# A change to a kernel

A Trainium2 kernel in raw Bass. Each change is traced through the code before it is run; then its result is given, and at the end why.

## The inputs

From the reference program:

~~~python
kernel_name = 'mk_xattn_ffn_d2_seqx_r4_553c8e'
~~~

The reference program's inputs, by name, type and shape:

~~~text
x: float32 [4, 512, 512]
ctx_2048: float32 [4, 512, 512]
mask_Bx1xS2_ff0: float32 [4, 1, 512]
L0_ffn_gate_w: float32 [64, 512]
L0_ffn_w_gate: float32 [64, 512, 352]
L0_ffn_w_up: float32 [64, 512, 352]
L0_ffn_w_down: float32 [64, 352, 512]
L0_ffn_sw_gate: float32 [512, 704]
L0_ffn_sw_up: float32 [512, 704]
L0_ffn_sw_down: float32 [704, 512]
L1_xattn_Wh: float32 [4, 128, 128]
L1_xattn_wg_w: float32 [512, 512]
L1_xattn_wo_w: float32 [512, 512]
L1_xattn_gn_gamma: float32 [512]
L1_xattn_gn_beta: float32 [512]
L1_ffn_router_w: float32 [16, 512]
L1_ffn_e_bias: float32 [16]
L1_ffn_gate_up_proj: float32 [16, 384, 512]
L1_ffn_down_proj: float32 [16, 512, 192]
L1_ffn_shared_gate_w: float32 [192, 512]
L1_ffn_shared_up_w: float32 [192, 512]
L1_ffn_shared_down_w: float32 [512, 192]
~~~

## The kernel

This version passes the check below. Parts that the changes do not touch are left out, as marked.

~~~python
import numpy as np
import concourse.bass as bass
from concourse import mybir
from contextlib import ExitStack
F32 = mybir.dt.float32
BF16 = mybir.dt.bfloat16
I32 = mybir.dt.int32
U32 = mybir.dt.uint32
ALU = mybir.AluOpType
ACT = mybir.ActivationFunctionType
AX = mybir.AxisListType
P = 128
B = 4
S = 512
D = 512
T = B * S
NT = T // P
KC = D // P
TB = S // P
# ... lines 20 to 28 left out
NH, HD = 4, 128
N_TILES0 = E0 * CAP // P
N_TILES1 = T * K1 // P + E1
AHEAD = 2
UNIT = 2 * P
UNITS = T // UNIT
# ... lines 35 to 40 left out
def chunks(width):
    return [(c, min(P, width - c)) for c in range(0, width, P)]
class Chain:
    def __init__(self, eng, sem):
        self.eng, self.sem, self.n = eng, sem, 0
    def __call__(self, ins):
        ins.then_inc(self.sem, 1)
        self.n += 1
        self.eng.wait_ge(self.sem, self.n)
class Program:
    def __init__(self, nc, dram, ctx):
        self.nc, self.dram, self.ctx, self.sems = nc, dram, ctx, []
        self.bank = [ctx.enter_context(nc.psum_tensor(f"bank{i}", [P, 512], F32)) for i in range(8)]
        self.x = self.sb(ctx, "x_res", [P, NT, D])
        self.xnT = None
        self.const = self.sb(ctx, "const", [P, C_ALL])
        self.up = self.sb(ctx, "up", [P, P], BF16)
        self.ones = self.sb(ctx, "ones", [P, P], BF16)
        self.tile_expert = self.sb(ctx, "tile_expert", [P, N_TILES1], I32)
        self.tile_begin = self.sb(ctx, "tile_begin", [P, N_TILES1], I32)
        self.ident = self.const[:, C_ID:C_ID + P]
    def sb(self, ctx, name, shape, dt=F32):
        return ctx.enter_context(self.nc.sbuf_tensor(name, shape, dt))
    def hold_xnT(self, ctx, name):
        self.xnT = self.sb(ctx, name, [P, KC, T])
    def sem(self, name):
        self.sems.append(self.nc.alloc_semaphore(name=name))
        return self.sems[-1]
    def clear_semaphores(self):
        self.nc.clear_and_free_semaphores(self.sems)
        self.nc.all_engine_barrier()
        self.sems = []
def rsqrt_steps(nc, link, out, var, sd, tmp):
    link(nc.vector.reciprocal(out, sd))
    link(nc.vector.tensor_tensor(tmp, out, out, ALU.mult))
    link(nc.vector.tensor_tensor(tmp, tmp, var, ALU.mult))
    link(nc.vector.tensor_scalar(tmp, tmp, -0.5, 1.5, ALU.mult, ALU.add))
    link(nc.vector.tensor_tensor(out, out, tmp, ALU.mult))
def cross_attention(pg):
    nc, x, bank = pg.nc, pg.x, pg.bank
    with ExitStack() as ctx:
        def sb(name, shape, dt=F32):
            return pg.sb(ctx, "xa_" + name, shape, dt)
        c = sb("context", [P, NT, S])
        xh = sb("normed", [P, NT, D])
        mask = sb("mask", [P, B, S])
        qx = sb("qx", [P, 2, TB, D], BF16)
        qc = sb("qc", [P, NT, S], BF16)
        qxT = sb("qxT", [P, 2, KC, P], BF16)
        t = sb("t", [P, 2, TB * D])
# ... lines 91 to 96 stand in the diff
        sd = sb("sd", [P, NT])
        rs = sb("rs", [P, NT])
        tmp = sb("tmp", [P, NT])
        am = sb("am", [P, 2, B])
        amp = sb("amp", [P, 2])
        amax = sb("amax", [P, 2])
        scale = sb("scale", [P, 2])
        undo = sb("undo", [P, 2])
        both = sb("both", [P, 1])
        const_in = pg.sem("xa_const_in")
# ... lines 107 to 112 stand in the diff
        normed = pg.sem("xa_normed")
        masked = pg.sem("xa_masked")
        row_max = pg.sem("xa_row_max")
        all_max = pg.sem("xa_all_max")
        scale_ready = pg.sem("xa_scale_ready")
        scaled = pg.sem("xa_scaled")
        quantised = pg.sem("xa_quantised")
        quantised_b = pg.sem("xa_quantised_b")
# ... lines 121 to 126 stand in the diff
        copied = pg.sem("xa_copied")
        product = pg.sem("xa_product")
        added = pg.sem("xa_added")
        listed = pg.sem("xa_listed")
        zeroed = pg.sem("xa_zeroed")
        zeros = sb("zeros", [P, D])
        bankb = [bank[i][:, :].bitcast(BF16)[:, 0:KC * P].rearrange("p (k t) -> p k t", k=KC) for i in (0, 1)]
        with nc.Block() as block:
            @block.sync
            def _(sp):
                sp.dma_start(pg.const[:], pg.dram["const"]).then_inc(const_in, 16)
                for b in range(B):
                    sp.dma_start(x[:, TB * b:TB * b + TB, :],
                                 pg.dram["x"][b].rearrange("(n p) d -> p n d", p=P)).then_inc(x_in[b], 16)
                for b in range(B):
                    sp.dma_start(c[:, TB * b:TB * b + TB, :],
                                 pg.dram["context"][b].rearrange("(n p) d -> p n d", p=P)).then_inc(c_in[b], 16)
# ... lines 144 to 149 stand in the diff
                sp.wait_ge(listed, 32 + 16 * NT)
            @block.gpsimd
            def _(pool):
                nc.gpsimd.memset(zeros[:], 0.0).then_inc(zeroed, 1)
                pool.wait_ge(row_max, 1)
                nc.gpsimd.partition_all_reduce(amax[:], amp[:], P, bass.bass_isa.ReduceOp.max).then_inc(all_max, 1)
                pool.wait_ge(mask_in, 16)
                pool.wait_ge(normed, NT)
                for b in range(B):
                    for i, dst in ((2 * b, flat(qc, b)), (2 * b + 1, qx[:, b % 2].rearrange("p n d -> p (n d)"))):
                        pool.wait_ge(lifted, i + 1)
                        if i % 2 and b >= 2:
                            pool.wait_ge(turned, TB * (b - 1))
                        nc.gpsimd.tensor_tensor(dst[:, HALF:], t[:, i % 2, HALF:], m[:, i % 2, HALF:],
                                                ALU.subtract).then_inc(lowered, 1)
                        pool.wait_ge(lowered, i + 1)
                        nc.gpsimd.tensor_scalar(dst[:, HALF:], dst[:, HALF:], FP8_MAX, -FP8_MAX, ALU.min,
                                                ALU.max).then_inc(quantised_b, 1)
                    for n in range(TB * b, TB * b + TB):
                        nc.gpsimd.tensor_tensor(x[:, n, :], x[:, n, :], mask[:, n // TB, :], ALU.add).then_inc(masked, 1)
            @block.scalar
            def _(act):
                def copies(b):
                    for n in range(TB * b, TB * b + TB):
                        act.wait_ge(turned, n + 1)
                        if n >= 2:
                            act.wait_ge(product, n - 1)
                        nc.scalar.copy(qxT[:, n % 2], bankb[n % 2]).then_inc(copied, 1)
                for b in range(B):
# ... lines 179 to 195 stand in the diff
            @block.vector
            def _(v):
                link = Chain(v, dve)
                v.wait_ge(const_in, 16)
                nc.vector.tensor_copy(pg.up[:], pg.const[:, C_UP:C_UP + P])
                nc.vector.memset(pg.ones[:], 1.0)
                link(nc.vector.tensor_copy(identb[:], pg.ident))
                for b in range(B):
                    tiles = range(TB * b, TB * b + TB)
                    four = slice(TB * b, TB * b + TB)
                    v.wait_ge(x_in[b], 16)
                    for n in tiles:
                        last = nc.vector.bn_stats(stats[:, n, :], x[:, n, :])
                    link(last)
                    for n in tiles:
                        last = nc.vector.bn_aggr(mv[:, n, :], stats[:, n, :])
                    link(last)
                    link(nc.vector.tensor_scalar(var[:, four], mv[:, four, 1], LN_EPS, None, ALU.add))
                    nc.vector.tensor_copy(tmp[:, four], var[:, four]).then_inc(var_ready, 1)
                    v.wait_ge(sd_ready, b + 1)
                    rsqrt_steps(nc, link, rs[:, four], var[:, four], sd[:, four], tmp[:, four])
                    for n in tiles:
                        nc.vector.tensor_scalar(xh[:, n, :], x[:, n, :], mv[:, n, 0:1], rs[:, n:n + 1],
                                                ALU.subtract, ALU.mult).then_inc(normed, 1)
                    v.wait_ge(normed, TB * b + TB)
                    nc.vector.tensor_reduce(am[:, 0, b:b + 1], xh[:, four, :], AX.XY, ALU.max,
                                            apply_absolute_value=True)
                for b in range(B):
                    v.wait_ge(c_in[b], 16)
                    last = nc.vector.tensor_reduce(am[:, 1, b:b + 1], c[:, TB * b:TB * b + TB, :], AX.XY, ALU.max,
                                                   apply_absolute_value=True)
                link(last)
                nc.vector.tensor_reduce(amp[:], am[:], AX.X, ALU.max).then_inc(row_max, 1)
                v.wait_ge(all_max, 1)
                link(nc.vector.tensor_scalar(undo[:], amax[:], 1e-12, None, ALU.max))
                link(nc.vector.reciprocal(scale[:], undo[:]))
                link(nc.vector.tensor_scalar(scale[:], scale[:], FP8_MAX, None, ALU.mult))
                link(nc.vector.reciprocal(undo[:], scale[:]))
                link(nc.vector.tensor_tensor(both[:], undo[:, 0:1], undo[:, 1:2], ALU.mult))
                nc.vector.tensor_copy(tmp[:, 0:1], both[:]).then_inc(scale_ready, 1)
                def quantise(i, dst):
                    v.wait_ge(scaled, i + 1)
                    if i >= 2:
                        v.wait_ge(quantised_b, i - 1)
                    bits = tb[:, i % 2, :].bitcast(mybir.dt.uint16)
                    link(nc.vector.tensor_scalar(m[:, i % 2].bitcast(mybir.dt.uint16), bits, EXPONENT_BITS, None,
                                                 ALU.bitwise_and))
                    link(nc.vector.tensor_scalar(m[:, i % 2], m[:, i % 2], MIN_NORMAL, SNAP, ALU.max, ALU.mult))
                    nc.vector.tensor_tensor(t[:, i % 2, :], t[:, i % 2, :], m[:, i % 2], ALU.add).then_inc(lifted, 1)
                    v.wait_ge(lifted, i + 1)
                    link(nc.vector.tensor_tensor(dst[:, 0:HALF], t[:, i % 2, 0:HALF], m[:, i % 2, 0:HALF],
                                                 ALU.subtract))
                    nc.vector.tensor_scalar(dst[:, 0:HALF], dst[:, 0:HALF], FP8_MAX, -FP8_MAX, ALU.min,
                                            ALU.max).then_inc(quantised, 1)
                def add(n):
                    v.wait_ge(product, n + 1)
                    v.wait_ge(masked, n + 1)
                    nc.vector.scalar_tensor_tensor(out=x[:, n, :], in0=bank[2 + n % 2][:], scalar=both[:, 0:1],
                                                   in1=x[:, n, :], op0=ALU.mult, op1=ALU.add).then_inc(added, 1)
                for b in range(B):
                    four = slice(TB * b, TB * b + TB)
                    quantise(2 * b, qc[:, four, :].rearrange("p n d -> p (n d)"))
                    if b >= 2:
                        v.wait_ge(turned, TB * (b - 1))
                    quantise(2 * b + 1, qx[:, b % 2].rearrange("p n d -> p (n d)"))
                    if b >= 1:
                        for n in range(TB * b - TB, TB * b):
                            add(n)
                for n in range(NT - TB, NT):
# ... lines 265 to 270 stand in the diff
                        pe.wait_ge(quantised_b, n // TB * 2 + 2)
                    if n >= 2:
                        pe.wait_ge(copied, n - 1)
                    for k in range(KC):
                        last = nc.tensor.transpose(bankb[n % 2][:, k, :], qx[:, n // TB % 2, n % TB, k * P:(k + 1) * P],
                                                   identb[:])
                    last.then_inc(turned, 1)
                def multiply(n):
                    pe.wait_ge(copied, n + 1)
                    if n >= 2:
                        pe.wait_ge(added, n - 1)
                    for k in range(KC):
# ... lines 283 to 291 stand in the diff
                multiply(NT - 1)
def layernorm(pg, name, rows=None, routed=None, preload=None):
    nc, x, bank = pg.nc, pg.x, pg.bank
    with ExitStack() as ctx:
        xh = pg.sb(ctx, name + "_normed", [P, 4, D])
        y = pg.sb(ctx, name + "_routed", [P, 2, TB, D]) if routed is not None else None
        stats = pg.sb(ctx, name + "_stats", [P, TB, 6])
        mv = pg.sb(ctx, name + "_mv", [P, NT, 2])
        var = pg.sb(ctx, name + "_var", [P, NT])
        sd = pg.sb(ctx, name + "_sd", [P, NT])
        rs = pg.sb(ctx, name + "_rs", [P, NT])
        tmp = pg.sb(ctx, name + "_tmp", [P, NT])
        dve = pg.sem(name + "_dve")
        fetched = [pg.sem(f"{name}_fetched{b}") for b in range(B)]
        summed = pg.sem(name + "_summed")
        var_ready = pg.sem(name + "_var_ready")
        sd_ready = pg.sem(name + "_sd_ready")
        normed = pg.sem(name + "_normed")
        turned = pg.sem(name + "_turned")
        copied = pg.sem(name + "_copied")
        stored = [pg.sem(f"{name}_stored{i}") for i in range(4)]
        with nc.Block() as block:
            if routed is not None:
                @block.gpsimd
                def _(pool):
                    for n in range(NT):
                        b = n // TB
                        pool.wait_ge(fetched[b], 16)
                        nc.gpsimd.tensor_tensor(x[:, n, :], x[:, n, :], y[:, b % 2, n % TB, :], ALU.add
                                                ).then_inc(summed, 1)
            @block.vector
            def _(v):
                link = Chain(v, dve)
                for b in range(B):
                    four = slice(TB * b, TB * b + TB)
                    for n in range(TB):
                        if routed is not None:
                            v.wait_ge(summed, TB * b + n + 1)
                        last = nc.vector.bn_stats(stats[:, n, :], x[:, TB * b + n, :])
                    link(last)
                    for n in range(TB):
                        last = nc.vector.bn_aggr(mv[:, TB * b + n, :], stats[:, n, :])
                    link(last)
                    link(nc.vector.tensor_scalar(var[:, four], mv[:, four, 1], LN_EPS, None, ALU.add))
                    nc.vector.tensor_copy(tmp[:, four], var[:, four]).then_inc(var_ready, 1)
                    v.wait_ge(sd_ready, b + 1)
                    rsqrt_steps(nc, link, rs[:, four], var[:, four], sd[:, four], tmp[:, four])
                    for n in range(TB * b, TB * b + TB):
                        if n >= 4:
                            v.wait_ge(turned, n - 3)
# ... lines 342 to 346 left out
            def _(act):
                for b in range(B):
# ... lines 349 to 351 left out
                    for n in range(TB * b, TB * b + TB):
                        act.wait_ge(turned, n + 1)
                        nc.scalar.copy(pg.xnT[:, :, n * P:(n + 1) * P],
# ... lines 355 to 366 left out
            def _(sp):
                if routed is not None:
                    for b in range(B):
                        if b >= 2:
                            sp.wait_ge(summed, TB * (b - 1))
                        sp.dma_start(y[:, b % 2], routed[b * S:(b + 1) * S, :].rearrange("(n p) d -> p n d", p=P)
# ... lines 373 to 381 left out
class Shared:
    def __init__(self, pg, ctx, layer):
        self.pg, self.nc, self.layer = pg, pg.nc, layer
# ... lines 385 to 402 left out
    def tensor(self, pe, u, piece, xT, xT_in, arrived):
        nc, bank, n = self.nc, self.pg.bank, self.n
        if piece < n:
# ... lines 406 to 408 left out
            elif c == 1:
# ... lines 410 to 435 left out
        nc, bank, x = self.nc, self.pg.bank, self.pg.x
# ... lines 437 to 448 left out
def route0(pg, experts, shared):
    nc, x, bank, dram = pg.nc, pg.x, pg.bank, pg.dram
    E, K = E0, K0
    KEPT = UNITS0 * UNIT // P
    with ExitStack() as ctx:
        def sb(n, shape, dt=F32):
            return pg.sb(ctx, "r0_" + n, shape, dt)
        xnT = sb("xnT", [P, KC, (KEPT + TB) * P])
# ... lines 457 to 469 left out
        at = sb("at", [P, TB, 8])
# ... lines 471 to 475 left out
        before = sb("before", [P, TB + 1, E], BF16)
# ... lines 477 to 500 left out
        with nc.Block() as block:
            @block.sync
            def _(sp):
                sp.dma_start(router[:], dram["router0"]).then_inc(router_in, 16)
                shared.load(sp)
                for b in range(B):
# ... lines 507 to 509 left out
                    for n in range(TB * b, TB * b + TB, 2):
                        if n >= KEPT:
                            sp.wait_ge(copied, n + 2)
                            sp.dma_start(dram["turned_rows"][n // 2], xnT[:, :, column(n):column(n) + UNIT]
# ... lines 514 to 532 left out
            def _(pe):
# ... lines 534 to 541 left out
                def choose(n):
                    pe.wait_ge(copied, n + 1)
                    at = half(n // TB).start + n % TB * E
                    for k in range(KC):
                        last = nc.tensor.matmul(bank[2][:, at:at + E], xnT[:, k, column(n):column(n) + P],
# ... lines 547 to 565 left out
                def piece(g):
                    u = g // STEP
                    shared.tensor(pe, u, g % STEP, xnT[:, :, u * UNIT:(u + 1) * UNIT], copied, 2 * u + 2)
# ... lines 569 to 578 left out
            def _(act):
# ... lines 580 to 583 left out
                def copies(b):
                    for n in range(TB * b, TB * b + TB):
# ... lines 586 to 588 left out
                        nc.scalar.copy(xnT[:, :, column(n):column(n) + P],
                                       bank[n % 2][:].rearrange("p (k t) -> p k t", k=KC)).then_inc(copied, 1)
                    act.wait_ge(routed, b + 1)
                    nc.scalar.copy(logits[:, b % 2], bank[2][:, half(b)].rearrange("p (n e) -> p n e", e=E)
# ... lines 593 to 611 left out
            def _(v):
# ... lines 613 to 634 left out
                def rank(b):
# ... lines 636 to 644 left out
                    link(nc.vector.tensor_copy(at[:], top_at[:]))
                def choose():
                    for n in range(TB):
                        last = nc.vector.tensor_tensor(chosen[:, n], at[:, n, 0:K].unsqueeze(2).to_broadcast([P, K, E]),
# ... lines 649 to 731 left out
def route1(pg, shared):
    nc, x, bank, dram = pg.nc, pg.x, pg.bank, pg.dram
    E, K = E1, K1
    PIECES = shared.n + 2
    with ExitStack() as ctx:
        def sb(n, shape, dt=F32):
            return pg.sb(ctx, "r1_" + n, shape, dt)
        xnT = sb("xnT", [P, KC, T])
# ... lines 740 to 752 left out
        at = sb("at", [P, TB, 8])
# ... lines 754 to 759 left out
        before = sb("before", [P, TB + 1, E], BF16)
# ... lines 761 to 766 left out
        after = sb("after", [P, N_TILES1, E])
# ... lines 768 to 785 left out
        with nc.Block() as block:
# ... lines 787 to 806 left out
            def _(pool):
                for n in range(NT):
                    if n % TB == 0:
                        pool.wait_ge(slots_ready, n // TB + 1)
                    for k in range(K):
                        nc.gpsimd.indirect_dma_start(
                            out=dram["list1"], out_offset=bass.IndirectOffsetOnAxis(ap=slots[:, n, k:k + 1], axis=0),
                            in_=entries[:, n, k, :], in_offset=None, bounds_check=E * T - 1,
# ... lines 815 to 817 left out
            def _(pe):
# ... lines 819 to 826 left out
                def choose(n):
                    pe.wait_ge(copied, n + 1)
                    at = half(n // TB).start + n % TB * E
                    for k in range(KC):
                        last = nc.tensor.matmul(bank[2][:, at:at + E], xnT[:, k, n * P:(n + 1) * P],
# ... lines 832 to 850 left out
                def piece(g):
                    u = g // PIECES
                    shared.tensor(pe, u, g % PIECES, xnT[:, :, u * UNIT:(u + 1) * UNIT], copied, 2 * u + 2)
# ... lines 854 to 866 left out
            def _(act):
# ... lines 868 to 871 left out
                def copies(b):
                    for n in range(TB * b, TB * b + TB):
                        act.wait_ge(turned, n + 1)
                        nc.scalar.copy(xnT[:, :, n * P:(n + 1) * P],
# ... lines 876 to 893 left out
            def _(v):
# ... lines 895 to 916 left out
                def rank(b):
# ... lines 918 to 928 left out
                    link(nc.vector.tensor_copy(at[:], top_at[:]))
                def choose():
                    for n in range(TB):
                        last = nc.vector.tensor_tensor(chosen[:, n], at[:, n, 0:K].unsqueeze(2).to_broadcast([P, K, E]),
# ... lines 933 to 960 left out
                def find_slots(b):
# ... lines 962 to 971 left out
                    link(nc.vector.scalar_tensor_tensor(out=slot[:], in0=at[:, :, 0:K], scalar=float(T), in1=slot[:],
                                                        op0=ALU.mult, op1=ALU.add))
                    nc.vector.tensor_copy(slots[:, TB * b:TB * b + TB, :], slot[:]).then_inc(slots_ready, 1)
                def place_tiles():
# ... lines 976 to 995 left out
                    link(nc.vector.scalar_tensor_tensor(out=begin[:], in0=te[:], scalar=float(T), in1=begin[:],
                                                        op0=ALU.mult, op1=ALU.add))
                    link(nc.vector.tensor_scalar(begin[:], begin[:], float(E * T), None, ALU.min))
# ... lines 999 to 1033 left out
        self.nc, self.dram = pg.nc, pg.dram
# ... lines 1035 to 1049 left out
def experts_and_shared0(pg, weights, shared):
    nc, bank, dram = pg.nc, pg.bank, pg.dram
# ... lines 1052 to 1055 left out
    with ExitStack() as ctx:
        def sb(n, shape, dt=F32):
            return pg.sb(ctx, "e0_" + n, shape, dt)
# ... lines 1059 to 1087 left out
        with nc.Block() as block:
# ... lines 1089 to 1124 left out
            def _(pool):
                def gather(j, i):
# ... lines 1127 to 1133 left out
                    nc.gpsimd.indirect_dma_start(
                        out=rows[i][:], out_offset=None, in_=dram["rows"],
                        in_offset=bass.IndirectOffsetOnAxis(ap=ids[i][:, 0:1], axis=0),
                        bounds_check=T - 1, oob_is_err=False).then_inc(rows_in[i], 16)
                def add(j, i):
# ... lines 1139 to 1146 left out
                    for e in range(2):
# ... lines 1148 to 1150 left out
                        nc.gpsimd.indirect_dma_start(
                            out=dram["total0"],
                            out_offset=bass.IndirectOffsetOnAxis(ap=targets[i][:, e:e + 1], axis=0),
                            in_=y[i][e * M:(e + 1) * M, :], in_offset=None, bounds_check=T + P - 1,
# ... lines 1155 to 1224 left out
            def _(act):
                def copy_xT(j):
                    act.wait_ge(row_turned, j + 1)
                    nc.scalar.copy(xT[:], bank[2][:].rearrange("p (k t) -> p k t", k=KC)).then_inc(xT_ready, 1)
# ... lines 1229 to 1251 left out
            def _(v):
                def multiply(j):
                    v.wait_ge(silued, j + 1)
                    nc.vector.tensor_tensor(h[:], silu[:], bank[1][:, 0:W], ALU.mult).then_inc(h_ready, 1)
# ... lines 1256 to 1261 left out
                with v.Fori(0, UNITS - UNITS0) as u:
                    for r in range(STEP):
                        j = u * STEP + r
                        multiply(j)
                        shared.vector(v, u + UNITS0, r)
                        copy_hT(j)
def expert_tiles1(pg, total):
    nc, bank, dram = pg.nc, pg.bank, pg.dram
    n_tiles, W, EARLY = N_TILES1, I1, 8
# ... lines 1271 to 1274 left out
    with ExitStack() as ctx:
        def sb(n, shape, dt=F32):
            return pg.sb(ctx, name + n, shape, dt)
# ... lines 1278 to 1309 left out
        with nc.Block() as block:
            @block.sync
            def _(sp):
# ... lines 1313 to 1330 left out
                def load_entries(j, i):
# ... lines 1332 to 1334 left out
                    begin = sp.value_load(pg.tile_begin[0:1, bass.ds(j, 1)], min_val=0, max_val=E1 * T)
# ... lines 1336 to 1342 left out
                for j in range(2, 2 + EARLY):
# ... lines 1344 to 1350 left out
                with sp.Fori(1, (n_tiles - EARLY) // 2) as q:
                    load_entries(2 * q + EARLY, 0)
                    load_entries(2 * q + EARLY + 1, 1)
                    pair(q)
                with sp.Fori((n_tiles - EARLY) // 2, n_tiles // 2 - 1) as q:
# ... lines 1356 to 1360 left out
            def _(pool):
                def gather(j, i, again=True):
# ... lines 1363 to 1369 left out
                    nc.gpsimd.indirect_dma_start(
                        out=rows[i][:], out_offset=None, in_=dram["rows"],
                        in_offset=bass.IndirectOffsetOnAxis(ap=ids[i][:, 0:1], axis=0),
                        bounds_check=T - 1, oob_is_err=False).then_inc(rows_in[i], 16)
                def add(j, i):
# ... lines 1375 to 1381 left out
                    nc.gpsimd.indirect_dma_start(
                        out=total, out_offset=bass.IndirectOffsetOnAxis(ap=targets[i][:, 0:1], axis=0),
                        in_=y[i][:], in_offset=None, bounds_check=T + P - 1, compute_op=ALU.add).then_inc(added, 16)
# ... lines 1385 to 1453 left out
            def _(act):
                def copy_xT(j, i):
                    act.wait_ge(row_turned, done(j))
                    act.wait_ge(gated, done(j) - 2)
                    nc.scalar.copy(xT[:, i], bank[4][:].rearrange("p (k t) -> p k t", k=KC)).then_inc(xT_ready, 1)
                def silus(j, i):
                    act.wait_ge(gated, done(j))
                    act.wait_ge(h_ready, done(j) - 2)
                    nc.scalar.activation(silu[:, i, :], bank[i][:, 0:W], ACT.Silu).then_inc(silued, 1)
                def store(j, i):
                    act.wait_ge(downed, done(j))
                    act.wait_ge(sums_done, j + 1)
                    nc.scalar.activation(y[i][:], bank[6 + i][:], ACT.Copy,
                                         scale=entries[:, j, 1:2].bitcast(F32)).then_inc(y_ready, 1)
                act.sem_inc(xT_ready, AHEAD)
                act.sem_inc(y_ready, AHEAD)
                copy_xT(0, 0)
                silus(0, 0)
                copy_xT(1, 1)
                with act.Fori(0, n_tiles // 2 - 1) as q:
                    silus(2 * q + 1, 1)
                    copy_xT(2 * q + 2, 0)
                    store(2 * q, 0)
                    silus(2 * q + 2, 0)
                    copy_xT(2 * q + 3, 1)
                    store(2 * q + 1, 1)
                silus(n_tiles - 1, 1)
                store(n_tiles - 2, 0)
                store(n_tiles - 1, 1)
            @block.vector
            def _(v):
                def multiply(j, i):
                    v.wait_ge(silued, j + 1)
                    v.wait_ge(h_turned, done(j) - 2)
                    nc.vector.tensor_tensor(h[:, i, :], silu[:, i, :], bank[i][:, W:2 * W], ALU.mult).then_inc(h_ready, 1)
                def copy_hT(j):
                    v.wait_ge(h_turned, done(j))
                    v.wait_ge(downed, done(j) - 1)
                    nc.vector.tensor_copy(hT[0:piece], bank[5][0:piece, 0:NP * P].rearrange("p (c t) -> p c t", c=NP)
                                          ).then_inc(hT_ready, 1)
                v.sem_inc(h_ready, AHEAD)
                v.sem_inc(hT_ready, AHEAD)
                multiply(0, 0)
                with v.Fori(0, n_tiles // 2 - 1) as q:
                    copy_hT(2 * q)
                    multiply(2 * q + 1, 1)
                    copy_hT(2 * q + 1)
                    multiply(2 * q + 2, 0)
                copy_hT(n_tiles - 2)
                multiply(n_tiles - 1, 1)
                copy_hT(n_tiles - 1)
class Retention:
    def __init__(self, pg, outer, ctx):
# ... lines 1507 to 1519 stand in the diff
        self.load(sp, 1, 1)
def retention(pg):
    with ExitStack() as outer:
        with ExitStack() as ctx:
            heads = Retention(pg, outer, ctx)
            layernorm(pg, "ln1", routed=pg.dram["total0"], preload=heads.preload)
            retention_heads(pg, ctx, heads)
        with ExitStack() as ctx:
            retention_out(pg, ctx, heads.o)
def retention_heads(pg, ctx, heads):
# ... lines 1530 to 1539 stand in the diff
    scored = pg.sem("rt_scored")
    decayed = pg.sem("rt_decayed")
    made_positive = pg.sem("rt_made_positive")
    weighed = pg.sem("rt_weighed")
    mixed = pg.sem("rt_mixed")
    o_ready = pg.sem("rt_o_ready")
    ones_ready = pg.sem("rt_ones_ready")
    with nc.Block() as block:
# ... lines 1548 to 1555 stand in the diff
            nc.gpsimd.memset(aT[:], 1.0).then_inc(ones_ready, 1)
# ... lines 1557 to 1590 stand in the diff
                head(2 * q, 0)
                head(2 * q + 1, 1)
        @block.scalar
        def _(act):
            act.sem_inc(drained, 4)
# ... lines 1596 to 1606 stand in the diff
                for j in range(TB):
                    act.wait_ge(mixed, h * TB + j + 1)
                    nc.scalar.copy(o_view[:, :, j, bass.ds(h * HD, HD)],
                                   bank[6 + j % 2][:].rearrange("p (b e) -> p b e", b=B)).then_inc(o_ready, 1)
        @block.vector
        def _(v):
            v.sem_inc(decayed, 2)
            v.wait_ge(ones_ready, 1)
            def head(h, i):
                for t in range(TB):
                    v.wait_ge(scored, h * TB + t + 1)
                    cols = slice(t * P, S)
                    nc.vector.tensor_tensor(aT[:, t, cols], bank[4 + t % 2][:, cols], decay[i][:, t, cols],
                                            ALU.mult).then_inc(decayed, 1)
                    v.wait_ge(made_positive, h * TB + t + 1)
                    nc.vector.tensor_scalar(aT[:, t, cols], aT[:, t, cols], 1.0, None, ALU.max).then_inc(weighed, 1)
            with v.Fori(0, NH // 2) as q:
                head(2 * q, 0)
                head(2 * q + 1, 1)
def retention_out(pg, ctx, o):
    nc, x, xnT, bank, dram = pg.nc, pg.x, pg.xnT, pg.bank, pg.dram
    def sb(n, shape, dt=F32):
        return pg.sb(ctx, "ro_" + n, shape, dt)
    wg = sb("wg", [P, KC, D])
    wo = sb("wo", [P, KC, D])
    gamma = sb("gamma", [P, D])
    beta = sb("beta", [P, D])
    wy = sb("wy", [P, 2, D])
    wyT = sb("wyT", [P, 2, KC, P])
    stats = sb("stats", [P, NT, 6])
    mv = sb("mv", [P, NT, 2])
    var = sb("var", [P, NT])
    sd = sb("sd", [P, NT])
    rs = sb("rs", [P, NT])
    tmp = sb("tmp", [P, NT])
    wg_in, wo_in, gb_in = pg.sem("ro_wg_in"), pg.sem("ro_wo_in"), pg.sem("ro_gb_in")
    dve = pg.sem("ro_dve")
    var_ready, sd_ready = pg.sem("ro_var_ready"), pg.sem("ro_sd_ready")
    centred = pg.sem("ro_centred")
    scaled = pg.sem("ro_scaled")
    normed = pg.sem("ro_normed")
    gated = pg.sem("ro_gated")
    wy_ready = pg.sem("ro_wy_ready")
    turned = pg.sem("ro_turned")
    copied = pg.sem("ro_copied")
    product = pg.sem("ro_product")
    added = pg.sem("ro_added")
    with nc.Block() as block:
        @block.sync
        def _(sp):
# ... lines 1657 to 1669 left out
        def _(act):
            act.wait_ge(var_ready, 1)
            nc.scalar.activation(sd[:], var[:], ACT.Sqrt).then_inc(sd_ready, 1)
            for n in range(NT):
# ... lines 1674 to 1676 left out
                nc.scalar.copy(wyT[:, n % 2], bank[2 + n % 2][:].rearrange("p (k t) -> p k t", k=KC)).then_inc(copied, 1)
# ... lines 1678 to 1707 left out
        def _(pe):
            pe.wait_ge(wg_in, 16)
            def gate(n):
                if n >= 2:
                    pe.wait_ge(wy_ready, n - 1)
                for k in range(KC):
                    last = nc.tensor.matmul(bank[n % 2][:], xnT[:, k, n * P:(n + 1) * P], wg[:, k, :],
# ... lines 1715 to 1724 left out
            def multiply(n):
                pe.wait_ge(copied, n + 1)
                if n >= 2:
                    pe.wait_ge(added, n - 1)
                for k in range(KC):
                    last = nc.tensor.matmul(bank[4 + n % 2][:], wyT[:, n % 2, k, :], wo[:, k, :],
                                            start=(k == 0), stop=(k == KC - 1))
                last.then_inc(product, 1)
# ... lines 1733 to 1735 left out
            for n in range(NT):
# ... lines 1737 to 1739 left out
                multiply(n)
def copy_rows(pg, rows, out):
    nc = pg.nc
    done = pg.sem("out_done")
    with nc.Block() as block:
        @block.sync
        def _(sp):
            for b in range(B):
                sp.dma_start(out[b * S:(b + 1) * S, :], rows[b * S:(b + 1) * S, :]).then_inc(done, 16)
# ... lines 1749 to 1761 left out
        pg = Program(nc, dram, ctx)
# ... lines 1763 to 1779 left out
def decay_table():
    gamma = (1.0 - 2.0 ** (-5.0 - np.arange(NH, dtype=np.float32))).astype(np.float32)
    at = np.arange(S, dtype=np.float32)
    expo = at[None, :] - at[:, None]
    d = np.where(expo[None] <= 0, np.power(gamma[:, None, None], np.minimum(expo, 0)[None]), np.float32(0)).astype(np.float32)
    d = d / np.sqrt(d.sum(axis=-1, dtype=np.float32))[:, None, :] / np.sqrt(np.float32(HD))
    return np.ascontiguousarray(d.transpose(0, 2, 1).reshape(NH, TB, P, S).transpose(0, 2, 1, 3)).astype(np.float32)
# ... lines 1787 to 1793 left out
    return c
def unused_slots(partition):
    return np.stack([T + partition, np.zeros_like(partition)], axis=1).astype(np.int32)
def rows_first(w):
    *lead, k, n = w.shape
    return np.ascontiguousarray(np.swapaxes(w.reshape(*lead, k // P, P, n), -3, -2))
def kernel(**inputs):
    import concourse.bacc as bacc
    from concourse.bass_utils import run_bass_kernel_spmd
    a = {k: np.asarray(v) for k, v in inputs.items()}
    gate_up0 = rows_first(np.concatenate([a["L0_ffn_w_gate"], a["L0_ffn_w_up"]], axis=2))
    gate_up0 = gate_up0.reshape(E0 // 2, 2, P, KC, 2 * I0).transpose(0, 2, 1, 3, 4)
    down0 = a["L0_ffn_w_down"]
    full0 = I0 // P * P
    down1 = a["L1_ffn_down_proj"].transpose(0, 2, 1)
    arrays = {
        "x": a["x"],
        "context": a["ctx_2048"],
        "contextT": a["ctx_2048"].transpose(2, 0, 1).reshape(NH, HD, T),
        "mask": np.broadcast_to(a["mask_Bx1xS2_ff0"].reshape(1, B * S), (P, B * S)),
        "const": constants(),
        "router0": rows_first(a["L0_ffn_gate_w"].T),
        "router1": rows_first(a["L1_ffn_router_w"].T),
        "e_bias": np.broadcast_to(a["L1_ffn_e_bias"].reshape(1, E1), (P, E1)),
        "shared_gate_up0": rows_first(np.concatenate([a["L0_ffn_sw_gate"], a["L0_ffn_sw_up"]], axis=1)),
        "shared_down0": a["L0_ffn_sw_down"],
        "shared_gate_up1": rows_first(np.concatenate([a["L1_ffn_shared_gate_w"].T, a["L1_ffn_shared_up_w"].T], axis=1)),
        "shared_down1": a["L1_ffn_shared_down_w"].T,
        "gate_up0": gate_up0,
        "down0": down0[:, :full0].reshape(E0 // 2, 2, full0 // P, P, D).transpose(0, 3, 1, 2, 4),
        "down_rest0": down0[:, full0:].reshape(E0 // 2, 2, I0 - full0, D).transpose(0, 2, 1, 3),
        "gate_up1": rows_first(a["L1_ffn_gate_up_proj"].transpose(0, 2, 1)).reshape(E1, P, KC, 2 * I1),
        "down1": down1.reshape(E1, 2, I1 // 2, D).transpose(0, 2, 1, 3).reshape(E1, I1 // 2, 2, D),
        "wh": a["L1_xattn_Wh"],
        "wg": rows_first(a["L1_xattn_wg_w"]),
        "wo": rows_first(a["L1_xattn_wo_w"]),
        "gamma": np.broadcast_to(a["L1_xattn_gn_gamma"].reshape(1, D), (P, D)),
        "beta": np.broadcast_to(a["L1_xattn_gn_beta"].reshape(1, D), (P, D)),
        "decay": decay_table(),
        "unused0": unused_slots(np.arange(N_TILES0 * P) // N_TILES0),
        "unused1": unused_slots(np.arange(E1 * T + P) % P),
    }
    nc = bacc.Bacc("TRN2", target_bir_lowering=False, num_devices=1)
    dram, sent = {}, {}
    for name, v in arrays.items():
        v = np.ascontiguousarray(v)
        sent[f"in_{name}"] = v
        dram[name] = nc.dram_tensor(f"in_{name}", v.shape, mybir.dt.from_np(v.dtype), kind="ExternalInput").ap()
    dram["rows"] = nc.dram_tensor("rows", (T, D), F32).ap()
# ... lines 1843 to 1848 stand in the diff
    build(nc, dram, out)
    r = run_bass_kernel_spmd(nc, [sent], core_ids=[0])
    return np.asarray(r.results[0]["out"]).reshape(B, S, D)
~~~

## The check

Each version is built for the chip and then run in the instruction-level simulator with its race detector on. The run must end, and the outputs must be finite and agree with the reference within bounds. A version can fail by a data race, a semaphore race, a deadlock, NaN or inf, wrong values, a read of memory that it has not written, or a refusal by the build. The simulator fills memory that was never written with NaN and refuses most reads of bytes that still belong to an earlier tile.

## Change 1, to the kernel above

~~~diff
--- before.py
+++ after.py
@@ -91,6 +91,9 @@
         tb = sb("tb", [P, 2, TB * D], BF16)
         m = sb("m", [P, 2, TB * D], BF16)
         identb = sb("identb", [P, P], BF16)
+        wh = sb("wh", [P, NH, HD])
+        cT = sb("cT", [P, T])
+        staged = [sb(f"staged{i}", [P, S]) for i in range(4)]
         stats = sb("stats", [P, NT, 6])
         mv = sb("mv", [P, NT, 2])
         var = sb("var", [P, NT])
@@ -107,6 +110,11 @@
         x_in = [pg.sem(f"xa_x_in{b}") for b in range(B)]
         c_in = [pg.sem(f"xa_c_in{b}") for b in range(B)]
         mask_in = pg.sem("xa_mask_in")
+        head_in = pg.sem("xa_head_in")
+        projected = pg.sem("xa_projected")
+        staged_ready = pg.sem("xa_staged_ready")
+        item_stored = [pg.sem(f"xa_item_stored{i}") for i in range(4)]
+        ITEMS = 2 * TB
         dve = pg.sem("xa_dve")
         var_ready = pg.sem("xa_var_ready")
         sd_ready = pg.sem("xa_sd_ready")
@@ -121,6 +129,10 @@
         lifted = pg.sem("xa_lifted")
         lowered = pg.sem("xa_lowered")
         HALF = TB * D * 9 // 16
+        EARLY = 16
+        def later(b):
+            each = (NH * ITEMS - EARLY) // B
+            return range(EARLY + b * each, EARLY + (b + 1) * each)
         def flat(buf, b):
             return buf[:, TB * b:TB * b + TB, :].rearrange("p n d -> p (n d)")
         turned = pg.sem("xa_turned")
@@ -144,6 +156,18 @@
                 sp.dma_start(mask[:], pg.dram["mask"].rearrange("p (b d) -> p b d", b=B)).then_inc(mask_in, 16)
                 for layer in range(2):
                     sp.dma_start(pg.dram[f"list{layer}"], pg.dram[f"unused{layer}"]).then_inc(listed, 16)
+                sp.dma_start(wh[:], pg.dram["wh"].rearrange("h d e -> d h e")).then_inc(head_in, 16)
+                for h in range(NH):
+                    if h:
+                        sp.wait_ge(projected, h * ITEMS)
+                    sp.dma_start(cT[:], pg.dram["contextT"][h]).then_inc(head_in, 16)
+                    for r in range(ITEMS):
+                        g = h * ITEMS + r
+                        sp.wait_ge(staged_ready, g + 1)
+                        to = pg.dram["keys"][h][:, r * S:(r + 1) * S] if r < TB else pg.dram["values"][h][:, r - TB, :]
+                        sp.dma_start(to, staged[g % 4][:]).then_inc(item_stored[g % 4], 16)
+                for i in range(4):
+                    sp.wait_ge(item_stored[i], 16 * (NH * ITEMS // 4))
                 sp.wait_ge(zeroed, 1)
                 for n in range(NT):
                     sp.dma_start(pg.dram["total0"][n * P:(n + 1) * P, :], zeros[:]).then_inc(listed, 16)
@@ -179,17 +203,25 @@
                     act.wait_ge(var_ready, b + 1)
                     nc.scalar.activation(sd[:, TB * b:TB * b + TB], var[:, TB * b:TB * b + TB],
                                          ACT.Sqrt).then_inc(sd_ready, 1)
+                def stage(items):
+                    for g in items:
+                        act.wait_ge(projected, g + 1)
+                        if g >= 4:
+                            act.wait_ge(item_stored[g % 4], 16 * (g // 4))
+                        nc.scalar.copy(staged[g % 4][:], bank[4 + g % 4][:]).then_inc(staged_ready, 1)
                 def multiply_scale(i, src, s):
                     if i >= 2:
                         act.wait_ge(quantised, i - 1)
                         act.wait_ge(quantised_b, i - 1)
                     nc.scalar.activation(tb[:, i % 2, :], src, ACT.Copy, scale=s)
                     nc.scalar.activation(t[:, i % 2, :], src, ACT.Copy, scale=s).then_inc(scaled, 1)
+                stage(range(EARLY))
                 act.wait_ge(scale_ready, 1)
                 for b in range(B):
                     four = slice(TB * b, TB * b + TB)
                     multiply_scale(2 * b, c[:, four, :].rearrange("p n d -> p (n d)"), scale[:, 1:2])
                     multiply_scale(2 * b + 1, xh[:, four, :].rearrange("p n d -> p (n d)"), scale[:, 0:1])
+                    stage(later(b))
                     if b:
                         copies(b - 1)
                 copies(B - 1)
@@ -265,6 +297,22 @@
                     add(n)
             @block.tensor
             def _(pe):
+                def project(items):
+                    for g in items:
+                        h, r = g // ITEMS, g % ITEMS
+                        if r == 0:
+                            pe.wait_ge(head_in, 16 * (h + 2))
+                        if g >= 4:
+                            pe.wait_ge(staged_ready, g - 3)
+                        if r < TB:
+                            last = nc.tensor.matmul(bank[4 + g % 4][:], wh[:, h, :], cT[:, r * S:(r + 1) * S],
+                                                    start=True, stop=True)
+                        else:
+                            for b in range(B):
+                                at = b * S + (r - TB) * P
+                                last = nc.tensor.matmul(bank[4 + g % 4][:, b * HD:(b + 1) * HD], cT[:, at:at + P],
+                                                        wh[:, h, :], start=True, stop=True)
+                        last.then_inc(projected, 1)
                 def turn(n):
                     if n % TB == 0:
                         pe.wait_ge(quantised, n // TB * 2 + 2)
@@ -283,9 +331,12 @@
                         last = nc.tensor.matmul(bank[2 + n % 2][:], qxT[:, n % 2, k, :], qc[:, n // TB * TB + k, :],
                                                 start=(k == 0), stop=(k == KC - 1))
                     last.then_inc(product, 1)
+                project(range(EARLY))
                 for n in range(NT):
-                    if n % TB == 0 and n:
-                        multiply(n - 1)
+                    if n % TB == 0:
+                        project(later(n // TB))
+                        if n:
+                            multiply(n - 1)
                     turn(n)
                     if n % TB:
                         multiply(n - 1)
@@ -1507,13 +1558,15 @@
         self.pg = pg
         self.o = pg.sb(outer, "rt_o", [P, NT, D])
         self.wh = [pg.sb(ctx, f"rt_wh{i}", [P, HD]) for i in range(2)]
-        self.cT = [pg.sb(ctx, f"rt_cT{i}", [P, T]) for i in range(2)]
+        self.kT = [pg.sb(ctx, f"rt_kT{i}", [P, T]) for i in range(2)]
+        self.vals = [pg.sb(ctx, f"rt_vals{i}", [P, TB, B * HD]) for i in range(2)]
         self.decay = [pg.sb(ctx, f"rt_decay{i}", [P, TB, S]) for i in range(2)]
         self.head_in = [pg.sem(f"rt_head_in{i}") for i in range(2)]
     def load(self, sp, h, i):
         dram = self.pg.dram
         sp.dma_start(self.wh[i][:], dram["wh"][h]).then_inc(self.head_in[i], 16)
-        sp.dma_start(self.cT[i][:], dram["contextT"][h]).then_inc(self.head_in[i], 16)
+        sp.dma_start(self.kT[i][:], dram["keys"][h]).then_inc(self.head_in[i], 16)
+        sp.dma_start(self.vals[i][:], dram["values"][h]).then_inc(self.head_in[i], 16)
         sp.dma_start(self.decay[i][:], dram["decay"][h]).then_inc(self.head_in[i], 16)
     def preload(self, sp):
         self.load(sp, 0, 0)
@@ -1530,10 +1583,8 @@
     nc, xnT, bank, dram = pg.nc, pg.xnT, pg.bank, pg.dram
     def sb(n, shape, dt=F32):
         return pg.sb(ctx, "rt_" + n, shape, dt)
-    o, wh, cT, decay, head_in = heads.o, heads.wh, heads.cT, heads.decay, heads.head_in
+    o, wh, kT, vals, decay, head_in = heads.o, heads.wh, heads.kT, heads.vals, heads.decay, heads.head_in
     qT = sb("qT", [P, T])
-    kT = sb("kT", [P, T])
-    vals = sb("vals", [P, TB, B * HD])
     aT = sb("aT", [P, TB, S])
     projected = pg.sem("rt_projected")
     drained = pg.sem("rt_drained")
@@ -1548,8 +1599,7 @@
         @block.sync
         def _(sp):
             for h in range(2, NH):
-                sp.wait_ge(projected, (h - 1) * 12)
-                sp.wait_ge(weighed, (h - 1) * TB)
+                sp.wait_ge(mixed, (h - 1) * TB)
                 heads.load(sp, h, h % 2)
         @block.gpsimd
         def _(pool):
@@ -1557,34 +1607,23 @@
         @block.tensor
         def _(pe):
             def head(h, i):
-                pe.wait_ge(head_in[i], (h - i) * 24 + 48)
-                for r in range(12):
-                    pe.wait_ge(drained, h * 12 + r + 1)
-                    b = r % 4
-                    if r < 4:
-                        last = nc.tensor.matmul(bank[b][:], wh[i][:], xnT[:, h, b * S:(b + 1) * S],
-                                                start=True, stop=True)
-                    elif r < 8:
-                        last = nc.tensor.matmul(bank[b][:], wh[i][:], cT[i][:, b * S:(b + 1) * S],
-                                                start=True, stop=True)
-                    else:
-                        for bb in range(B):
-                            t0 = bb * S + b * P
-                            last = nc.tensor.matmul(bank[b][:, bb * HD:(bb + 1) * HD], cT[i][:, t0:t0 + P], wh[i][:],
-                                                    start=True, stop=True)
-                    last.then_inc(projected, 1)
-                pe.wait_ge(drained, h * 12 + 12 + 4)
+                pe.wait_ge(head_in[i], (h - i) * 32 + 64)
+                for b in range(B):
+                    pe.wait_ge(drained, h * B + b + 1)
+                    nc.tensor.matmul(bank[b][:], wh[i][:], xnT[:, h, b * S:(b + 1) * S],
+                                     start=True, stop=True).then_inc(projected, 1)
+                pe.wait_ge(drained, h * B + B + 4)
                 for t in range(TB):
                     pe.wait_ge(decayed, h * TB + t + 1)
                     for b in range(B):
-                        last = nc.tensor.matmul(bank[4 + t % 2][:, t * P:S], kT[:, b * S + t * P:b * S + t * P + P],
+                        last = nc.tensor.matmul(bank[4 + t % 2][:, t * P:S], kT[i][:, b * S + t * P:b * S + t * P + P],
                                                 qT[:, b * S + t * P:(b + 1) * S], start=(b == 0), stop=(b == B - 1))
                     last.then_inc(scored, 1)
                 pe.wait_ge(weighed, h * TB + TB)
                 for j in range(TB):
                     pe.wait_ge(o_ready, h * TB + j + 1)
                     for t in range(TB):
-                        last = nc.tensor.matmul(bank[6 + j % 2][:], aT[:, t, j * P:(j + 1) * P], vals[:, t, :],
+                        last = nc.tensor.matmul(bank[6 + j % 2][:], aT[:, t, j * P:(j + 1) * P], vals[i][:, t, :],
                                                 start=(t == 0), stop=(t == TB - 1))
                     last.then_inc(mixed, 1)
             with pe.Fori(0, NH // 2) as q:
@@ -1596,11 +1635,9 @@
             act.sem_inc(o_ready, 2)
             o_view = o[:].rearrange("p (b j) d -> p b j d", b=B)
             with act.Fori(0, NH) as h:
-                for r in range(12):
-                    act.wait_ge(projected, h * 12 + r + 1)
-                    b = r % 4
-                    dst = qT[:, b * S:(b + 1) * S] if r < 4 else kT[:, b * S:(b + 1) * S] if r < 8 else vals[:, b, :]
-                    nc.scalar.copy(dst, bank[b][:]).then_inc(drained, 1)
+                for b in range(B):
+                    act.wait_ge(projected, h * B + b + 1)
+                    nc.scalar.copy(qT[:, b * S:(b + 1) * S], bank[b][:]).then_inc(drained, 1)
                 for t in range(TB):
                     act.wait_ge(decayed, h * TB + t + 3)
                     nc.scalar.activation(aT[:, t, t * P:S], aT[:, t, t * P:S], ACT.Abs).then_inc(made_positive, 1)
@@ -1843,6 +1880,8 @@
     dram["turned_rows"] = nc.dram_tensor("turned_rows", (UNITS, P, KC, UNIT), F32).ap()
     for layer, slots in ((0, N_TILES0 * P), (1, E1 * T + P)):
         dram[f"list{layer}"] = nc.dram_tensor(f"list{layer}", (slots, 2), I32).ap()
+    dram["keys"] = nc.dram_tensor("keys", (NH, P, T), F32).ap()
+    dram["values"] = nc.dram_tensor("values", (NH, P, TB, B * HD), F32).ap()
     dram["total0"] = nc.dram_tensor("total0", (T + P, D), F32).ap()
     dram["total1"] = nc.dram_tensor("total1", (T + P, D), F32).ap()
     out = nc.dram_tensor("out", (T, D), F32, kind="ExternalOutput").ap()
~~~

### Trace

1. The diff, in order:
   - `cross_attention` gains SBUF tensors `wh` [P,4,128], `cT` [P,2048] and four `staged` [P,512].
   - It gains semaphores `head_in`, `projected`, `staged_ready`, `item_stored[0..3]`, and `ITEMS = 8`.
   - `EARLY = 16` and `later(b)` split 32 items.
   - SP loads `wh` and `cT` per head, and stores each item to DRAM `keys` or `values`.
   - ACT gains `stage`, copying `bank[4 + g % 4]` to `staged[g % 4]`: 16 items early, then `stage(later(b))` per batch before `copies(b - 1)`.
   - PE gains `project`: 16 items early, then `project(later(n // TB))` at n = 0, 4, 8, 12.
   - `Retention` holds `kT` and `vals` twice in place of `cT`, loaded by DMA. `head_in` counts go from 48 to 64, with step 32 per pair.
   - `retention_heads` drops the key and value projections. `projected` and `drained` go from 12 to 4 per head, and SP waits on `mixed`.
   - Two DRAM tensors are added.

2. Does SBUF hold the additions? The phase's large tensors, in bytes: x, context and normed 98304, mask 8192, qx 8192, qc 16384, qxT 2048, t 16384, tb and m 16384, identb 256, zeros 2048. The new ones are 2048 + 8192 + 8192 = 18432. That comes to about 186600 plus small statistics and constants, against roughly 208 KiB (212992). `C_ALL` is left out, but the printed constants are small. Retention gives x, xnT and o 98304, `kT`, `vals` and decay 49152, qT and aT 16384, wh 1024, about 165000. During layernorm, 24576 replaces the qT and aT part. Both fit.

3. Are the new matmul operands legal? The keys item has `wh[:, h, :]` [128,128] stationary and `cT[:, r*S:(r+1)*S]` 512 columns moving, filling one 2 KiB bank. The values item makes four matmuls of 128 columns in one bank, each `start=True`. By the Trainium skill's PSUM page, a first matmul clears bits over the bank but not data. Since none of the four accumulates, the earlier columns survive.

4. Does `head_in` protect `cT`? Head 0 waits 16*2 = 32, which is `wh` plus `cT`, both in full. Head 1 waits 48, and SP issues its load after `projected` >= 8, when all eight items of head 0 have been read. Head 3 waits 80, issued after 24. The loads are ordered against the readers.

5. Are `staged` and banks 4 to 7 reused safely? For g = 4, PE waits `staged_ready` >= 1, so item 0 has left bank 4. ACT waits `item_stored[0]` >= 16, so store 0 has landed. For g = 31, PE waits 28 and ACT waits `item_stored[3]` >= 112, seven stores. The final SP wait is 16 * (32 // 4) = 128, eight stores each. Each slot has one store outstanding at most. No other printed user of banks 4 to 7 exists in this phase. These counts close.

6. Does the early part run through? ACT does the four Sqrt steps first, which need only DVE. PE runs items 0 to 15, ACT stages them, and SP stores them and loads head 1. None needs `scale_ready`. DVE reaches `scale_ready` from x, context and the Pool all-reduce, independently of the items. So ACT passes `stage(range(EARLY))` and `act.wait_ge(scale_ready, 1)`.

7. How do the later parts interleave? `each` = (32 - 16) // 4 = 4, so `later(0)` = 16..19, `later(1)` = 20..23, `later(2)` = 24..27, `later(3)` = 28..31.
   - ACT: scale 0, scale 1, stage 16..19; b = 1: scale 2, scale 3, stage 20..23, `copies(0)`; b = 2: scale 4, scale 5, stage 24..27, `copies(1)`.
   - PE: n = 0: project 16..19, `turn(0)`; n = 1: `turn(1)`, `multiply(0)`; n = 2: `turn(2)`, `multiply(1)`; n = 3: `turn(3)`, `multiply(2)`; n = 4: project 20..23, `multiply(3)`, `turn(4)`.

8. Can PE reach project 20? At n = 1 `turn(1)` needs no copied value, then `multiply(0)` does `pe.wait_ge(copied, n + 1)`, that is `copied` >= 1. The only increment of `copied` is on `nc.scalar.copy(qxT[:, n % 2], bankb[n % 2])` inside `copies`. Its first call is `copies(0)`, in ACT's b = 1 trip.

9. Can ACT reach `copies(0)`? In that trip `stage(later(b))` stands before `if b: copies(b - 1)`. Item 20 does `act.wait_ge(projected, 21)`. After project 16..19, `projected` is 20. The 21st increment comes from PE's item 20 at n = 4, behind `multiply(0)` in PE's stream.

10. Does something else release either side? Scales 2 and 3 need `quantised` and `quantised_b` >= 1 and 2, supplied by DVE and Pool for items 0 and 1, so ACT does arrive at item 20's wait. No `sem_inc` on `copied` or `projected` appears in this phase, whose sections are fully given. Both waits sit in in-order streams. PE waits for `copied` 1 with `projected` at 20, and ACT waits for `projected` 21 with `copied` at 0. This is a closed cycle on every schedule. SP then stalls too, at `staged_ready` >= 21.

11. Remaining places, briefly. In retention `head_in[i]` waits (h - i)*32 + 64: head 0 needs 64, four DMAs, and head 2 on slot 0 needs 128. PE's `drained` wait is h*4 + b + 1 with preset 4, so head 0 needs 1 to 4, and the full wait 8 covers the four copies. SP reloads a slot after `mixed` >= (h - 1)*4: h = 2 needs 4, all of head 0, which covers `kT`, `vals`, `wh` and `decay` reads. These close.

12. Weighing: the retention side and slot reuse hold. The circular wait between PE's `multiply(0)` and ACT's staging of item 20 is certain and is met in the first phase, before any retention work. The forecast is a deadlock.

Verdict before the run: it deadlocks (chance of passing: 2 in 100).

### Result

The version deadlocked.

~~~text
DeadlockException: Deadlock detected!
simulate(): machine quiescent with 39 timeline(s) still parked — deadlock:
  core 0 I-111: parked on SemWait { wait: SyncWait { sync_type: semaphore, id: 112, ant_name: Some("xa_staged_ready"), wait_mode: sem_ge_imm, wait_value: Some(21), wait_reg: None }, receive_overhead_ns: 0 }
  core 0 I-190: parked on SemWait { wait: SyncWait { sync_type: semaphore, id: 128, ant_name: Some("xa_lifted"), wait_mode: sem_ge_imm, wait_value: Some(5), wait_reg: None }, receive_overhead_ns: 35 }
  core 0 I-295: parked on SemWait { wait: SyncWait { sync_type: semaphore, id: 111, ant_name: Some("xa_projected"), wait_mode: sem_ge_imm, wait_value: Some(21), wait_reg: None }, receive_overhead_ns: 4 }
  core 0 I-588: parked on SemWait { wait: SyncWait { sync_type: semaphore, id: 132, ant_name: Some("xa_product"), wait_mode: sem_ge_imm, wait_value: Some(1), wait_reg: None }, receive_overhead_ns: 11 }
  core 0 I-757: parked on SemWait { wait: SyncWait { sync_type: semaphore, id: 131, ant_name: Some("xa_copied"), wait_mode: sem_ge_imm, wait_value: Some(1), wait_reg: None }, receive_overhead_ns: 29 }
[cut]
~~~

## Trying a fix

Steps 8 to 10 found this cycle: xa_copied at 1 is PE's wait in multiply(0), xa_projected at 21 is ACT's wait for item 20. SP (xa_staged_ready 21), DVE (xa_product 1) and Pool (xa_lifted 5) only follow. ACT must run copies(b - 1) before stage(later(b)).

~~~diff
--- before.py
+++ after.py
@@ -222,7 +222,7 @@
                     multiply_scale(2 * b, c[:, four, :].rearrange("p n d -> p (n d)"), scale[:, 1:2])
                     multiply_scale(2 * b + 1, xh[:, four, :].rearrange("p n d -> p (n d)"), scale[:, 0:1])
-                    stage(later(b))
                     if b:
                         copies(b - 1)
+                    stage(later(b))
                 copies(B - 1)
             @block.vector
~~~

With copies(0) first, PE gets copied 1 to 4, runs multiply(0) to multiply(2) and reaches project 20..23, whose first wait, staged_ready 17, was met by item 16. multiply(2) needs added 1, which DVE gives after scales 2 and 3; those still precede copies(0). Later batches repeat this order, shifted by four tiles. No count or buffer changes. The remaining risk is a hidden fault in the retention phase, whose printed counts close. Chance of passing: 92 in 100.

The patched version passed the check.

The run confirms that swapping the two calls on ACT ends the cycle in the simulator, with no second fault behind it; the patched version was not run on a chip. The patch cures the fault and keeps the whole change. It gives up staging `later(b)` ahead of `copies(b - 1)`, an order that PE's program never allowed. By the code, PE could instead project each later group one batch ahead, which no run tested.

## Why change 1 failed

The deciding rule comes from the code: two engines' in-order programs must not each wait for an increment that lies behind the other's own wait. Before the change, `copies(b - 1)` followed the two scales directly, and the scales' waits rest on quantising work by DVE and Pool that is already fed. The waits inside `copies` are for turns and products that PE issues ahead of its waits for those same copies. A chip would hang too (not run), since the two semaphore waits can never be met.

The trace in hindsight. The forecast was right. Steps 7 to 10 decided it: they laid out the item order, found both waits and found no other increment, and they hold. Step 1 has two slips that do not touch the forecast. It says that SP loads `wh` and `cT` per head, but `wh` is loaded once, before the loop over heads, and only `cT` is loaded per head. It also gives the retention `head_in` step as 32 per pair, but `(h - i) * 32` with `h - i` going from 0 to 2 makes it 64 per pair, as step 11's 64 and 128 show. Step 2's SBUF total leaned on `C_ALL`, which is left out; the patched version, with the same buffers, settles that it fits. The patched version also supports the closures of steps 3 to 5 and step 11 in the simulator, because the repair leaves those lines alone.

To carry over. When work is interleaved into two engines' in-order programs, write both orders side by side for the first trip where they differ. Check that neither waits for an item that the other issues only after a wait for something that lies behind the first engine's wait.
